# A change to a kernel

A Trainium2 kernel in raw Bass. Each change is traced through the code before it is run; then its result is given, and at the end why.

## The inputs

From the reference program:

~~~python
kernel_name = 'mk_adj_ffn_d1_adj_r2_0653f6'
~~~

The reference program's inputs, by name, type and shape:

~~~text
x: float32 [8, 1024, 128]
adj: float32 [8, 1024, 1024]
L0_gnn_w_se: float32 [3, 128]
L0_gnn_b_se: float32 [3]
L0_gnn_conv1_w: float32 [128, 128, 1]
L0_gnn_bn1_g: float32 [128]
L0_gnn_bn1_b: float32 [128]
L0_gnn_bn1_m: float32 [128]
L0_gnn_bn1_v: float32 [128]
L0_gnn_conv2_w: float32 [128, 128, 17]
L0_gnn_bn2_g: float32 [128]
L0_gnn_bn2_b: float32 [128]
L0_gnn_bn2_m: float32 [128]
L0_gnn_bn2_v: float32 [128]
L0_gnn_w_msg: float32 [128, 128]
L0_gnn_b_msg: float32 [128]
L0_gnn_w_ih: float32 [384, 256]
L0_gnn_b_ih: float32 [384]
L0_gnn_w_hh: float32 [384, 128]
L0_gnn_b_hh: float32 [384]
L0_ffn_attention_mask: float32 [8, 1, 1, 2048]
L0_ffn_wr: float32 [128, 1]
L0_ffn_br: float32 [1]
L0_ffn_w1: float32 [128, 512]
L0_ffn_b1: float32 [512]
L0_ffn_w2: float32 [512, 128]
L0_ffn_b2: float32 [128]
~~~

## The kernel

This version passes the check below. Parts that the changes do not touch are left out, as marked.

~~~python
from contextlib import ExitStack
import numpy as np
import concourse.bass as bass
from concourse import mybir
F32 = mybir.dt.float32
F32R = mybir.dt.float32r
BF16 = mybir.dt.bfloat16
U32, I32 = mybir.dt.uint32, mybir.dt.int32
ALU = mybir.AluOpType
ACT = mybir.ActivationFunctionType
P = 128
B = 8
N = 1024
T = N // P
D = 128
HALF = 512
NH = N // HALF
TH = HALF // P
K2 = 17
KO = K2 // 2
# ... lines 21 to 27 stand in the diff
S = 3
EPS = 1e-5
KEEP = N // 2 - 1
NE, NA = 2, 4
NX = 4
ROW = 2 * D + 2
R_W, R_AT = 2 * D, 2 * D + 1
# ... lines 35 to 43 stand in the diff
def constants():
    c = np.zeros((P, N_CONST), np.float32)
    c[:, C_ID:C_ID + P] = np.eye(P)
    c[:, C_TRI:C_TRI + P] = np.tril(np.ones((P, P)), -1)
# ... lines 48 to 61 left out
V_BIH, V_BHH, V_F1, V_F2, V_BR, V_BSE, V_MSG = 8, 11, 14, 18, 19, 20, 21
V_WR = V_MSG + D
N_LOADED = V_WR + D
# ... lines 65 to 70 stand in the diff
N_W = W_F2
def rows_of_embedding(a):
    r = np.zeros((P,) + a.shape[1:], a.dtype)
# ... lines 74 to 77 left out
def lay_out(i):
    g = {k.split("_", 1)[1]: np.asarray(v) for k, v in i.items() if k.startswith("L0_")}
    vecs = [g["gnn_bn1_g"], g["gnn_bn1_b"], g["gnn_bn1_m"], g["gnn_bn1_v"],
            g["gnn_bn2_g"], g["gnn_bn2_b"], g["gnn_bn2_m"], g["gnn_bn2_v"],
            *g["gnn_b_ih"].reshape(3, D), *g["gnn_b_hh"].reshape(3, D),
            *g["ffn_b1"].reshape(HT, D), g["ffn_b2"], np.repeat(g["ffn_br"], P),
            rows_of_embedding(g["gnn_b_se"])]
    vec = np.concatenate([np.stack(vecs, 1), np.tile(g["gnn_b_msg"], (P, 1)),
                          np.tile(g["ffn_wr"].T, (P, 1))], 1)
    ih = g["gnn_w_ih"].reshape(3, D, 2, D).transpose(3, 0, 2, 1).reshape(D, 6 * D)
    hh = g["gnn_w_hh"].reshape(3, D, D).transpose(2, 0, 1).reshape(D, 3 * D)
    f2 = g["ffn_w2"].reshape(HT, P, D).transpose(1, 0, 2).reshape(P, HT * D)
# ... lines 90 to 96 stand in the diff
    with ctx:
        def sb(name, shape, dt=F32):
            return ctx.enter_context(nc.sbuf_tensor(name, shape, dt))
        def bank(name):
            return ctx.enter_context(nc.psum_tensor(name, [P, HALF], F32))
        def sem(name):
            return ctx.enter_context(nc.semaphore(name))
        def f32(ap):
            return ap.bitcast(F32)
# ... lines 106 to 110 left out
        vec = sb("vec", [P, N_VEC])
        def col(k, n=1):
            return vec[:, k:k + n]
# ... lines 114 to 124 stand in the diff
        st = sb("st", [P, 2, T, 6])
        psum, pdif, pvar, nmean = (sb(n, [P, T]) for n in ("psum", "pdif", "pvar", "nmean"))
# ... lines 127 to 131 left out
        xT = sb("xT", [P, 2, N])
        xTH = sb("xTH", [P, 2, N], F32R)
# ... lines 134 to 149 stand in the diff
        gn = sb("gn", [P, NH, HALF])
        E = tr
# ... lines 152 to 158 stand in the diff
             [xflat[:, (HT + j) * HALF:(HT + j + 1) * HALF] for j in range(2)] + [xT[:, 0, half_] for half_ in
                                                                                  (slice(0, HALF), slice(HALF, N))]]
        Y = wk[:, :].rearrange("p (q n) -> p q n", q=2)
        O = xn[:, :, :].rearrange("p (q c) d -> p q c d", q=2)
        R = sb("R", [P, 2, T, ROW])
# ... lines 164 to 178 stand in the diff
        C0, C1 = bank("C0"), bank("C1")
        Db, Mb, Nb, Cb = (D0, D1), (M0, M1), (N0, N1), (C0, C1)
        w_in, c2_in, cst_in = sem("w_in"), sem("c2_in"), sem("cst_in")
# ... lines 182 to 186 left out
        prep_pool, prep_dve = sem("prep_pool"), sem("prep_dve")
        wH_ok, wL_ok = sem("wH_ok"), sem("wL_ok")
# ... lines 189 to 198 stand in the diff
        part1, part2 = sem("part1"), sem("part2")
        stats2, rstd2_ok = sem("stats2"), sem("rstd2_ok")
        c2_ps, xcH_ok, xcL_ok = sem("c2_ps"), sem("xcH_ok"), sem("xcL_ok")
        d_ps, exp_ok, k_ps, A_ok, nm_ps = (sem("d_ps"), sem("exp_ok"), sem("k_ps"), sem("A_ok"),
                                           sem("nm_ps"))
# ... lines 204 to 206 left out
        q1_ok, q2_ok, d_ok, e_ok, o_ok = (sem("q1_ok"), sem("q2_ok"), sem("d_ok"), sem("e_ok"),
                                          sem("o_ok"))
        back_ps, x1_ok = sem("back_ps"), sem("x1_ok")
# ... lines 210 to 217 left out
        f1_ps, g_ok, f2_in = sem("f1_ps"), sem("g_ok"), sem("f2_in")
# ... lines 219 to 224 left out
        def wait(eng, s, b, per, k):
            v = b * per + k
            if not isinstance(v, int) or v > 0:
                eng.wait_ge(s, v)
# ... lines 229 to 236 left out
        def half(h):
            return slice(h * HALF, (h + 1) * HALF)
# ... lines 239 to 241 left out
        out_rows = out.rearrange("b n d -> (b n) d")
# ... lines 243 to 256 stand in the diff
                if b > 1:
                    sp.wait_ge(x_in[b % 2], 16 * (b // 2))
                sp.dma_start(xall[:, b % NX, :, :], x_v[b]).then_inc(x_in[b % 2], 16)
            def load_adj(b):
                sp.wait_ge(k_ps, NU * b)
                sp.dma_start(adjb[:, :, :], adj_v[b]).then_inc(adj_in, 16)
            def load_adj0(t0, t1, pieces):
                if pieces:
                    sp.wait_ge(wL_ok, pieces)
                sp.dma_start(adjb[:, t0:t1, :], adj_v[0][:, t0:t1]).then_inc(adj0_in, 16)
# ... lines 267 to 271 left out
            def load_sel(b):
                sp.wait_ge(sel_out[b % 2], 16 * T * (b // 2 + 1))
                if b == 0:
                    sp.wait_ge(blank_out, 16 * B)
                if b >= NXS:
                    o_ = b - NXS
                    sp.wait_ge(out_done[o_ % 2], 16 * TH * (o_ // 2 + 1))
                sp.dma_start(Xs[:, b % NXS, :, :], sel[b].rearrange("(c p) r -> p c r", p=P)).then_inc(
                    sel_in[b % NXS], 16)
            for h, landed in ((0, x0_in), (1, x_in[0])):
                hs = slice(h * TH, (h + 1) * TH)
                sp.dma_start(xall[:, 0, hs, :], x_v[0][:, hs]).then_inc(landed, 16)
            sp.dma_start(cst[:, :], const).then_inc(cst_in, 16)
            sp.dma_start(vec[:, 0:N_LOADED], vectors).then_inc(vec_in, 16)
            sp.dma_start(raw_w[:, 0:W_IH], weights[:, 0:W_IH]).then_inc(w_in, 16)
            sp.dma_start(raw_c2, conv2_w).then_inc(c2_in, 16)
            sp.dma_start(wmsg[:, :], weights[:, W_MSG:W_MSG + D]).then_inc(wmsg_in, 16)
# ... lines 289 to 299 stand in the diff
            for b in range(B):
# ... lines 301 to 303 left out
                        load_x(b + NX - 1)
# ... lines 305 to 311 stand in the diff
                load_sel(b)
            for q in range(2):
                sp.wait_ge(base_out[q], 16 * (B // 2))
                sp.wait_ge(out_done[q], 16 * TH * (B // 2))
        @block.gpsimd
        def _(pool):
            nc.gpsimd.memset(col(V_EXP, T), -0.5).then_inc(prep_pool, 1)
# ... lines 319 to 322 left out
            def statistics(b, k, stats, part, done, rs, nm):
                s_, per = st[:, k, :, :], 5
# ... lines 325 to 349 left out
            def products(b, q):
                pool.wait_ge(xn2_ok, b + 1)
                wait(pool, rank_ok, b - 1, T, T)
                for h in range(NH):
                    ts = slice(h * TH, (h + 1) * TH)
                    nc.gpsimd.tensor_tensor(W[:, half(h)].rearrange("p (t d) -> p t d", t=TH), R[:, q, ts, 0:D],
                                            wr.unsqueeze(1).broadcast_to([P, TH, D]), ALU.mult).then_inc(prod_ok, 1)
            def inv_std2():
                pool.wait_ge(agg, 2)
                nc.gpsimd.tensor_tensor(rstd2[:, B - 1, :], ve[:, :], col(V_EXP, T), ALU.pow).then_inc(rstd2_ok, 1)
            inv_std(0)
# ... lines 361 to 366 stand in the diff
                pool.wait_ge(prep_pool, 2 + 2 * n)
                nc.gpsimd.tensor_tensor(col(tt), col(tt), col(V_EXP), ALU.pow).then_inc(prep_pool, 1)
# ... lines 369 to 388 left out
            def rows_home(b, p):
                pool.wait_ge(base_out[p], 16 * (b // 2 + 1))
                for c in range(TH):
                    pool.wait_ge(O_ok, TH * b + c + 1)
                    at = Xs[:, b % NXS, c, R_AT:R_AT + 1].bitcast(U32)
# ... lines 394 to 420 stand in the diff
                    products(b - 1, 1 - q)
# ... lines 422 to 441 left out
        def _(act):
            def relu_conv1(b):
                for h in range(NH):
                    at = slice(PH + h * HALF // 2, PH + (h + 1) * HALF // 2)
# ... lines 446 to 471 stand in the diff
                    wait(act, sH_ok, b, NH, h + 1)
                    nc.scalar.activation(U[:, hs], f32(sH[:, hs]), ACT.Identity, bias=mask(U_ONE),
                                         scale=mask(U_HI)).then_inc(UV0_ok, 1)
                    nc.scalar.activation(V[:, hs], f32(sH[:, hs]), ACT.Identity, bias=mask(V_ONE),
                                         scale=mask(V_HI)).then_inc(UV0_ok, 1)
            def relu_msg(b):
                for h in range(NH):
                    wait(act, mb_ok, b, NH, h + 1)
# ... lines 480 to 497 stand in the diff
                    if t % TH == TH - 1:
                        i.then_inc(xn_ok, 1)
            def normalise2(b, q, ts):
                if ts[0] == 0:
                    wait(act, rstd2_ok, b, 1, 1)
                    wait(act, x1_ok, b, NH, NH)
# ... lines 504 to 506 left out
                for t in ts:
                    i = nc.scalar.activation(R[:, q, t, 0:D], xall[:, b % NX, t, :], ACT.Identity,
                                             bias=nmr2[:, b, t:t + 1], scale=rstd2[:, b, t:t + 1])
                if ts[-1] == T - 1:
                    i.then_inc(xn2_ok, 1)
# ... lines 512 to 517 stand in the diff
                    if b > 0 and u in N2_AT:
# ... lines 519 to 538 left out
            def gates(b, h):
# ... lines 540 to 542 left out
                nc.scalar.activation(ga[:, h, :], nh[:, :], ACT.Identity, bias=col(V_NHB),
                                     scale=0.5).then_inc(ga_ok, 1)
# ... lines 545 to 548 left out
            def candidate(b, h):
                wait(act, q2_ok, b, NH, h + 1)
                wait(act, back_ps, b - 1, NH, NH)
                nc.scalar.activation(gn[:, h, :], ga[:, h, :], ACT.Tanh, bias=col(V_BIH + 2)).then_inc(gn_ok, 1)
            nc.scalar.preload_act_table(ACT.Exp)
            act.wait_ge(w_in, 16)
            def hi_of_weights(n):
                raw, dst = PIECES[n]
# ... lines 557 to 578 stand in the diff
                exps(b)
# ... lines 580 to 589 left out
            def gelu(b, p, j):
# ... lines 591 to 593 left out
                nc.scalar.activation(g[p][j], up_banks[(HT * b + j) % LU][:, :], ACT.Gelu_apprx_tanh,
                                     bias=col(V_F1 + j)).then_inc(g_ok, 1)
# ... lines 596 to 624 left out
        def _(dve):
            TS, TT, STT = nc.vector.tensor_scalar, nc.vector.tensor_tensor, nc.vector.scalar_tensor_tensor
# ... lines 627 to 664 left out
            def parameters():
# ... lines 666 to 674 left out
                small(TS(col(V_GB, 2), col(V_GB, 2), 0.5, None, ALU.mult), False)
                small(TS(col(V_NHB), col(V_BHH + 2), 0.5, None, ALU.mult), False)
                assert n_dve == N_PARAM
            def lo_of_weights(n):
                raw, dst = PIECES[n]
                dve.wait_ge(wH_ok, n + 1)
# ... lines 681 to 690 stand in the diff
                    wait(dve, xT_ok, b, NH, h + 1)
# ... lines 692 to 707 stand in the diff
                STT(ga[:, h, :], tr[:, h, :], 1.0, ga[:, h, :], ALU.add, ALU.mult).then_inc(q1_ok, 1)
                wait(dve, q1_ok, b, NH, h + 1)
                wait(dve, gate_ps, b, 8, 4 * h + 4)
                TT(ga[:, h, :], ga[:, h, :], ni[:, :], ALU.add).then_inc(q2_ok, 1)
            def blend(b, h):
                wait(dve, d_ok, b, NH, h + 1)
                wait(dve, tz_ok, b, NH, h + 1)
                STT(ga[:, h, :], tz[:, h, :], 1.0, ga[:, h, :], ALU.add, ALU.mult).then_inc(e_ok, 1)
                wait(dve, e_ok, b, NH, h + 1)
                STT(gn[:, h, :], ga[:, h, :], 0.5, gn[:, h, :], ALU.mult, ALU.add).then_inc(o_ok, 1)
            def add_msg_bias(b):
                for h in range(NH):
                    wait(dve, m_ps, b, NH, h + 1)
                    if h == 0:
# ... lines 722 to 733 stand in the diff
                    wait(dve, UV0_ok, b, 2 * NH, 2 * h + 2)
                    STT(U[:, hs], f32(sL[:, hs]), mask(U_LO), f32(U[:, hs]), ALU.mult, ALU.add).then_inc(UV_ok, 1)
                    STT(V[:, hs], f32(sL[:, hs]), mask(V_LO), f32(V[:, hs]), ALU.mult, ALU.add).then_inc(UV_ok, 1)
            def state_to_nodes(b, bank_):
                for h in range(NH):
                    wait(dve, back_ps, b, NH, h + 1)
                    xs = xall[:, b % NX, h * TH:(h + 1) * TH, :]
                    TT(xs, xs, bank_[h][:, :].rearrange("p (t d) -> p t d", t=TH), ALU.add).then_inc(x1_ok, 1)
            def conv_sum(b, k):
                wait(dve, c2_ps, b, 2, k + 1)
                wait(dve, pre_ok, b, 2, k + 1)
                hs = half(k)
# ... lines 746 to 759 stand in the diff
                    wait(dve, nmH_ok, b, NH, h + 1)
                    TT(nmL[:, half(h)], Nb[h][:, :], f32(nmH[:, half(h)]), ALU.subtract).then_inc(nmL_ok, 1)
            def node_weights(b, q):
                wait(dve, prod_ok, b, NH, NH)
                nc.vector.tensor_reduce(wv[:, :], W[:, :].rearrange("p (t d) -> p t d", t=T), mybir.AxisListType.X,
                                        ALU.add).then_inc(dot_ok, 1)
                wait(dve, dot_ok, b, 1, 1)
# ... lines 767 to 773 stand in the diff
                    wait(dve, ridx_ok, b - 1, NH, NH)
                else:
                    TS(junk[:, k, 0:t * P], W[:, 0:t * P], w, None, ALU.is_ge, ALU.add,
                       accum_out=acc[:, 0, t:t + 1])
                TS(junk[:, k, t * P:N], W[:, t * P:], w, None, ALU.is_gt, ALU.add, accum_out=acc[:, 1, t:t + 1])
                i = STT(junk[:, k, N:], W[:, t * P:(t + 1) * P], w, tril, ALU.is_equal, ALU.mult,
                        accum_out=acc[:, 2, t:t + 1])
                i.then_inc(rank_ok, 1)
            def indices(b, q, h):
# ... lines 783 to 788 left out
                TT(ridx[:, q, ts], acc[:, 0, ts], acc[:, 1, ts], ALU.add).then_inc(ridx_ok, 1)
# ... lines 790 to 793 left out
            lo_of_weights(0)
# ... lines 795 to 823 stand in the diff
                    indices(b - 2, q, 1)
                conv_sum(b, 0)
                for u in range(NU):
# ... lines 827 to 935 left out
        def _(pe):
            MM, TR = nc.tensor.matmul, nc.tensor.transpose
            def three(out_, wgt, hi, lo, start, stop):
                MM(out_, wgt(0), hi, start=start, stop=False)
                MM(out_, wgt(0), lo, start=False, stop=False)
                return MM(out_, wgt(1), hi, start=False, stop=stop)
# ... lines 942 to 947 left out
            def conv1(b, q):
                wait(pe, q2_ok, b - 1, NH, 1)
                for h in range(NH):
                    wait(pe, xTL_ok, b, NH, h + 1)
                    three(Db[h][:, :], weight(W_C1), xTH[:, q, half(h)], xTL[:, q, half(h)],
                          True, True).then_inc(c1_ps, 1)
            def embedding(b, q):
                wait(pe, tz_ok, b - 1, NH, 1)
                for h in range(NH):
                    three(Mb[h][:, :], weight(W_SE), xTH[:, q, half(h)], xTL[:, q, half(h)],
                          True, True).then_inc(s_ps, 1)
            def messages(b, q):
                if b == 0:
# ... lines 961 to 996 stand in the diff
                    wait(pe, o_ok, b, NH, NH)
                    for k in range(TH):
                        i = TR(bank_[h][:, k * P:(k + 1) * P], gn[:, h, k * P:(k + 1) * P], ident)
                    i.then_inc(back_ps, 1)
            def row_of_weights(b, q, h, bank_):
# ... lines 1002 to 1006 left out
            def front(b, u):
                t, h = divmod(u, NH)
                if u == 0:
                    wait(pe, UV_ok, b, 2 * NH, 2 * NH)
                    if b == 0:
                        pe.wait_ge(adj0_in, 48)
                    else:
                        wait(pe, adj_in, b, 16, 0)
                    wait(pe, msg_ok, b, NH, NH)
                    wait(pe, s_ok, b, 2 * NH, 2 * NH)
# ... lines 1017 to 1029 stand in the diff
                    if b > 0 and u == row_at(b) + 1:
                        wait(pe, y2_ok, b, 2, 2)
                        for h in range(NH):
                            row_of_weights(b - 1, 1 - q, h, Cb[h])
                    if u == NU + 1 and not last:
                        wait(pe, exp_ok, b, NU, NU)
# ... lines 1036 to 1048 stand in the diff
                def wh(gate):
                    return weight(W_HH + gate * D)
                if isinstance(b, int) and b == 0:
                    pe.wait_ge(wL_ok, len(PIECES))
                if h == 0:
                    wait(pe, A_ok, b, NU, NU)
# ... lines 1055 to 1062 left out
            def gru_rest(b, h, q, parts, last):
                r, z, ni, nh, X, XC, NM, wi, wh = parts
# ... lines 1065 to 1074 left out
                three(r[:, :], wi(0, 1), *NM, False, True).then_inc(gate_ps, 1)
                three(z[:, :], wi(1, 1), *NM, False, True).then_inc(gate_ps, 1)
                three(ni[:, :], wi(2, 1), *NM, False, True).then_inc(gate_ps, 1)
            pe.wait_ge(cst_in, 16)
            nodes_to_features(0)
            pe.wait_ge(wL_ok, 1)
            def step(b, q, first, last):
                conv1(b, q)
# ... lines 1083 to 1092 stand in the diff
                    gru_rest(b, h, q, gru(b, h, q), last)
            over_batches(pe, step)
            def sel_to_features(b):
                pe.wait_ge(sel_in[b % NXS], 16 * (b // NXS + 1))
                if b == 0:
                    pe.wait_ge(q2_ok, NH * (B - 1) + 1)
# ... lines 1099 to 1170 left out
def kernel(**inputs):
# ... lines 1172 to 1175 left out
    vectors, weights, conv2_w = lay_out(inputs)
# ... lines 1177 to 1186 left out
~~~

## The check

Each version is built for the chip and then run in the instruction-level simulator with its race detector on. The run must end, and the outputs must be finite and agree with the reference within bounds. A version can fail by a data race, a semaphore race, a deadlock, NaN or inf, wrong values, a read of memory that it has not written, or a refusal by the build. The simulator fills memory that was never written with NaN and refuses most reads of bytes that still belong to an earlier tile.

## Change 1, to the kernel above

~~~diff
--- before.py
+++ after.py
@@ -21,7 +21,11 @@
 KE = KO + 1
 PAD = K2 // 2
 PH = PAD // 2
-LP = HALF + PAD
+LP = HALF + PAD + 2
+LZ = HALF + PAD + 1
+Q = HALF // 2
+LQ = Q + PH
+KQ = KO // 2
 HID = 4 * D
 HT = HID // D
 NU = T * NH
@@ -35,9 +39,8 @@
 NXS = 7
 LAG = 3
 W_AT, W_LAST = 11, 10
-SPLIT = 1
 N2_AT = (1, 2, 3, 5)
-EARLY = {3: 0, 5: 1, 7: 2}
+EARLY = {3: 0, 7: 1, 11: 2}
 C_ID, C_TRI, C_MASK = 0, P, 2 * P
 U_HI, U_LO, U_ONE, V_HI, V_LO, V_ONE = range(6)
 N_CONST = 2 * P + 6
@@ -65,6 +68,11 @@
 V_SC1, V_SC2, V_SH1, V_SH2, V_T1, V_T2, V_GB, V_NHB, V_EXP = (
     N_LOADED + k for k in (0, 1, 2, 3, 4, 5, 6, 8, 9))
 N_VEC = V_EXP + T
+T_S, T_SC, T_WEC, T_WOC = 0, KO, KO + KQ, KO + 2 * KQ
+T_WE = KO + 3 * KQ
+T_WO = T_WE + KE
+N_TAP = T_WO + KO
+N_SUM = T_WE
 W_C1, W_SE, W_MSG, W_IH = 0, D, 2 * D, 3 * D
 W_HH, W_F1 = W_IH + 6 * D, W_IH + 9 * D
 W_F2 = W_F1 + HID
@@ -90,7 +98,8 @@
     wall = np.concatenate([g["gnn_conv1_w"][:, :, 0].T, rows_of_embedding(g["gnn_w_se"]).T,
                            g["gnn_w_msg"].T, ih, hh, g["ffn_w1"], f2], 1)
     taps = g["gnn_conv2_w"].transpose(1, 2, 0)
-    conv2 = np.concatenate([taps[:, 0::2], taps[:, 1::2]], 1).reshape(D, K2 * D)
+    conv2 = np.concatenate([taps[:, 0:K2 - 1:4], taps[:, 2:K2 - 1:4], taps[:, K2 - 1:],
+                            taps[:, 1::4], taps[:, 3::4]], 1).reshape(D, K2 * D)
     return vec, wall, conv2
 def build(nc, x, adj, vectors, weights, conv2_w, const, out):
     ctx = ExitStack()
@@ -114,11 +123,10 @@
         bmsg = col(V_MSG, D)
         wr = col(V_WR, D)
         wall = sb("wall", [P, 2, N_W], F32R)
-        wc2 = sb("wc2", [P, 2, (KO + K2) * D], F32R)
+        wc2 = sb("wc2", [P, 2, N_TAP * D], F32R)
         def weight(at):
             return lambda k: wall[:, k, at:at + D]
         xall = sb("xall", [P, NX, T, D])
-        wf2 = sb("wf2", [P, HT, D])
         wmsg = sb("wmsg", [P, D])
         adjb = sb("adjb", [P, T, N])
         xn = sb("xn", [P, T, D])
@@ -134,16 +142,14 @@
         xTL = sb("xTL", [P, 2, N], F32R)
         wk = sb("wk", [P, N])
         hab = sb("hab", [P, 2, LP])
-        bH = sb("bH", [P, LP], F32R)
-        bL = sb("bL", [P, LP], F32R)
-        ef = sb("ef", [P, 4, LP], F32R)
-        sH = sb("sH", [P, N], F32R)
-        sL = sb("sL", [P, N], F32R)
+        zR = sb("zR", [P, 2, 2, 3, LQ], F32R)
         U = sb("U", [P, N], F32R)
         V = sb("V", [P, N], F32R)
-        xc = ef[:, :, PH:PH + HALF]
-        nmH, nmL = sH, sL
+        zflat = zR[:, :, :, :, :].rearrange("p k z r m -> p k (z r m)")
+        xc = zflat[:, :, 6 * LQ - N:]
+        nmH, nmL = V, U
         msgF = sb("msgF", [P, T, D])
+        wf2 = msgF[:, 0:HT, :]
         tr = sb("tr", [P, NH, HALF])
         tz = sb("tz", [P, NH, HALF])
         ga = sb("ga", [P, NH, HALF])
@@ -152,7 +158,7 @@
         A = [tz[:, 0, :], tz[:, 1, :], ga[:, 0, :], ga[:, 1, :]]
         flat = adjb[:, :, :].rearrange("p t n -> p (t n)")
         raw_w, raw_c2 = flat[:, 0:N_W], flat[:, N_W:N_W + K2 * D]
-        raw_s = flat[:, N_W + K2 * D:N_W + (K2 + KO) * D]
+        raw_s = flat[:, N_W + K2 * D:N_W + (K2 + N_SUM) * D]
         Xs = flat[:, 0:NXS * TH * ROW].rearrange("p (s c r) -> p s c r", s=NXS, c=TH)
         xflat = xall[:, :, :, :].rearrange("p s t d -> p (s t d)")
         g = [[xflat[:, j * HALF:(j + 1) * HALF] for j in range(HT)],
@@ -164,15 +170,21 @@
         W = sb("W", [P, N])
         junk = sb("junk", [P, 2, N + P], BF16)
         efF = junk[:, :, :].rearrange("p k n -> p (k n)").bitcast(F32)
-        eF, fF = efF[:, 0:HALF], efF[:, HALF:N + 1]
+        eF, fF = efF[:, 0:LZ], efF[:, LP:LP + LZ]
+        scratch = tr[:, :, :].rearrange("p h n -> p (h n)")
+        EF1 = scratch[:, 0:2 * LQ]
+        EF3 = EF1
+        EF2 = xn[:, :, :].rearrange("p t d -> p (t d)")[:, 0:2 * LQ]
+        C1S = scratch[:, N - Q:N]
         G1 = tz[:, 0, :]
+        GS = (tz[:, 1, :], ga[:, 1, :])
         acc = sb("acc", [P, 3, T])
         wv = sb("wv", [P, T])
         blank = sb("blank", [1, ROW])
         ridx = sb("ridx", [P, 2, T], U32)
         sel = [nc.dram_tensor(f"sel{b}", (HALF, ROW), F32).ap() for b in range(B)]
         N_PARAM = 10
-        T0_TAPS, T0_FREE = N_W // N, -(-(N_W + (K2 + KO) * D) // N)
+        T0_TAPS, T0_FREE = N_W // N, -(-(N_W + (K2 + N_SUM) * D) // N)
         D0, D1 = bank("D0"), bank("D1")
         M0, M1 = bank("M0"), bank("M1")
         N0, N1 = bank("N0"), bank("N1")
@@ -189,10 +201,10 @@
         stats1, rstd_ok, xn_ok = sem("stats1"), sem("rstd_ok"), sem("xn_ok")
         mom1, mom2, agg = sem("mom1"), sem("mom2"), sem("agg")
         xT_ps, xT_ok, xTH_ok, xTL_ok = sem("xT_ps"), sem("xT_ok"), sem("xTH_ok"), sem("xTL_ok")
-        sum_w = sem("sum_w")
-        c1_ps, ab_ok, bH_ok, bL_ok = sem("c1_ps"), sem("ab_ok"), sem("bH_ok"), sem("bL_ok")
-        ef_ok, efH_ok, efL_ok = sem("ef_ok"), sem("efH_ok"), sem("efL_ok")
-        g1_ps, g1_ok, pre_ok, y2_ok = sem("g1_ps"), sem("g1_ok"), sem("pre_ok"), sem("y2_ok")
+        sum_w, pair_w = sem("sum_w"), sem("pair_w")
+        c1_ps, ab_ok, z_ok, zH_ok, zL_ok = sem("c1_ps"), sem("ab_ok"), sem("z_ok"), sem("zH_ok"), sem("zL_ok")
+        p1_ps, c1s_ok, g1_ok, gs_ok = sem("p1_ps"), sem("c1s_ok"), sem("g1_ok"), sem("gs_ok")
+        cc_ps, pre_ok, y2_ok = sem("cc_ps"), sem("pre_ok"), sem("y2_ok")
         s_ps, s_ok, sH_ok, sL_ok = sem("s_ps"), sem("s_ok"), sem("sH_ok"), sem("sL_ok")
         UV0_ok, UV_ok = sem("UV0_ok"), sem("UV_ok")
         m_ps, mb_ok, msg_ok = sem("m_ps"), sem("mb_ok"), sem("msg_ok")
@@ -243,14 +255,33 @@
         def scattered(q, b):
             wait_sel, wait_base = 16 * T * (b // 2), 16 * (b // 2)
             return (sel_out[q], wait_sel), (base_out[q], wait_base)
-        PIECES = [(raw_w[:, 0:W_IH], wall[:, :, 0:W_IH]), (raw_c2, wc2[:, :, KO * D:]),
-                  (raw_s, wc2[:, :, 0:KO * D]), (raw_w[:, W_IH:], wall[:, :, W_IH:])]
+        def taps(at, n):
+            return slice(at * D, (at + n) * D)
+        PIECES = [(raw_w[:, 0:W_IH], wall[:, :, 0:W_IH]),
+                  (raw_s[:, taps(T_S, T_WEC)], wc2[:, :, taps(T_S, T_WEC)]),
+                  (raw_s[:, taps(T_WEC, 2 * KQ)], wc2[:, :, taps(T_WEC, 2 * KQ)]),
+                  (raw_c2, wc2[:, :, taps(T_WE, K2)]), (raw_w[:, W_IH:], wall[:, :, W_IH:])]
+        TAPS_IN = 4
+        RAW_E, RAW_LAST, RAW_O = raw_c2[:, taps(0, KO)], raw_c2[:, taps(KO, 1)], raw_c2[:, taps(KE, KO)]
+        ZB, ZEF1, ZE, ZEF2, ZF, ZEF3 = range(1, 7)
+        NZ = 6
+        EF1_AT, E_AT, F_AT, EF2_AT, EF3_AT = range(1, 6)
+        def phase(ap, s, n=LQ):
+            return ap[:, s:s + 2 * n - 1:2]
+        def odd_row(z):
+            return zR[:, :, z, 0, :]
+        def diff_rows(z):
+            return zflat[:, :, (3 * z + 1) * LQ:(3 * z + 3) * LQ]
         def parity(ap, k):
             return ap.rearrange("p (m two) -> p two m", two=2)[:, k, :]
         def xc_parity(k, p):
-            return ef[:, k:k + 2, PH:PH + HALF].rearrange("p h (m two) -> p h two m", two=2)[:, :, p, :]
-        def in_halves(ap):
-            return ap.rearrange("p (h m) -> p h m", h=NH)
+            return xc[:, k, :].rearrange("p (r s two) -> p two s r", s=2, two=2)[:, p, :, :]
+        def x_parity(ap, p):
+            return ap.rearrange("p (r s two) -> p two s r", s=2, two=2)[:, p, :, :]
+        def phases(ap):
+            return ap.rearrange("p (s r) -> p s r", s=2)
+        def on_phases(ap):
+            return ap.unsqueeze(1).broadcast_to([P, 2, Q])
         @block.sync
         def _(sp):
             def load_x(b):
@@ -289,11 +320,10 @@
             load_x(1)
             sp.dma_start(raw_w[:, W_IH:], weights[:, W_IH:N_W]).then_inc(w2_in, 16)
             load_adj0(T0_FREE, T, 0)
-            load_adj0(T0_TAPS, T0_FREE, 3)
-            load_adj0(0, T0_TAPS, 4)
+            load_adj0(T0_TAPS, T0_FREE, TAPS_IN)
+            load_adj0(0, T0_TAPS, TAPS_IN + 1)
             for b in range(2, NX):
                 load_x(b)
-            sp.dma_start(wf2[:, :, :], weights[:, N_W:].rearrange("p (j d) -> p j d", d=D)).then_inc(f2_in, 16)
             sp.wait_ge(blank_ok, 2)
             for b in range(B):
                 sp.dma_start(sel[b][HALF - 1:HALF, :], blank[:, :]).then_inc(blank_out, 16)
@@ -305,7 +335,10 @@
                 if b < B - 1:
                     load_adj(b + 1)
             sp.wait_ge(k_ps, NU * B)
-            for b in range(NXS):
+            load_sel(0)
+            sp.wait_ge(nm_ps, NU * B)
+            sp.dma_start(wf2[:, :, :], weights[:, N_W:].rearrange("p (j d) -> p j d", d=D)).then_inc(f2_in, 16)
+            for b in range(1, NXS):
                 load_sel(b)
             store_base(B - 1)
             for b in range(NXS, B):
@@ -361,6 +394,11 @@
             nc.gpsimd.memset(blank[:, 0:R_AT], 0.0).then_inc(blank_ok, 1)
             nc.gpsimd.iota(blank[:, R_AT:R_AT + 1].bitcast(I32), [[1, 1]], base=B * N,
                            channel_multiplier=0).then_inc(blank_ok, 1)
+            pool.wait_ge(c2_in, 16)
+            nc.gpsimd.tensor_tensor(raw_s[:, taps(T_WEC, KQ)], RAW_E[:, 0:KQ * D], RAW_E[:, KQ * D:],
+                                    ALU.add).then_inc(pair_w, 1)
+            nc.gpsimd.tensor_tensor(raw_s[:, taps(T_WOC, KQ)], RAW_O[:, 0:KQ * D], RAW_O[:, KQ * D:],
+                                    ALU.add).then_inc(pair_w, 1)
             pool.wait_ge(vec_in, 16)
             for n, (vv, tt) in enumerate(((V_V1, V_T1), (V_V2, V_T2))):
                 nc.gpsimd.tensor_scalar(col(tt), col(vv), EPS, None, ALU.add).then_inc(prep_pool, 1)
@@ -394,27 +432,44 @@
                     nc.gpsimd.indirect_dma_start(
                         out_rows, bass.IndirectOffsetOnAxis(ap=at, axis=0), O[:, p, c, :], None,
                         bounds_check=B * N - 1, oob_is_err=False).then_inc(out_done[p], 16)
+            def phase_differences(ef, z):
+                nc.gpsimd.tensor_tensor(ef[:, 0:LQ], phase(z, 0), phase(z, 1), ALU.subtract)
+                nc.gpsimd.tensor_tensor(ef[:, LQ:2 * LQ], phase(z, 2), phase(z, 1), ALU.subtract).then_inc(z_ok, 1)
+            def differences_of_b(b):
+                wait(pool, ab_ok, b, NH, NH)
+                wait(pool, q1_ok, b - 1, NH, NH)
+                phase_differences(EF1, hab[:, 1, :])
             def differences(b):
-                wait(pool, ab_ok, b, NH, NH)
                 if b > 1:
                     pool.wait_ge(rank_ok, T * (b - 2) + T - 3)
                 a, bb = hab[:, 0, :], hab[:, 1, :]
-                nc.gpsimd.tensor_tensor(eF, a[:, PH:PH + HALF], bb[:, PH:PH + HALF],
-                                        ALU.subtract).then_inc(ef_ok, 1)
-                nc.gpsimd.tensor_tensor(fF, a[:, PH:PH + HALF + 1], bb[:, PH - 1:PH + HALF],
-                                        ALU.subtract).then_inc(ef_ok, 1)
-            def residual(b, q):
-                wait(pool, g1_ok, b, 1, 1)
-                wait(pool, sL_ok, b, NH, NH)
-                for k in range(2):
-                    nc.gpsimd.tensor_tensor(wk[:, half(k)], G1, parity(xT[:, q, :], k), ALU.add).then_inc(pre_ok, 1)
+                nc.gpsimd.tensor_tensor(eF, a[:, 0:LZ], bb[:, 0:LZ], ALU.subtract).then_inc(z_ok, 1)
+                nc.gpsimd.tensor_tensor(fF, a[:, 1:LZ + 1], bb[:, 0:LZ], ALU.subtract).then_inc(z_ok, 1)
+            def differences_of_e(b):
+                wait(pool, z_ok, b, 5, E_AT)
+                wait(pool, xT_ps, b, NH, NH)
+                phase_differences(EF2, eF)
+            def differences_of_f(b):
+                wait(pool, z_ok, b, 5, F_AT)
+                wait(pool, zL_ok, b, NZ, ZEF1)
+                phase_differences(EF3, fF)
+            def residual(b, q, k):
+                if k == 0:
+                    wait(pool, sL_ok, b, NH, NH)
+                wait(pool, gs_ok, b, 2, k + 1)
+                nc.gpsimd.tensor_tensor(phases(wk[:, half(k)]), phases(GS[k]), x_parity(xT[:, q, :], k),
+                                        ALU.add).then_inc(pre_ok, 1)
             def step(b, q, first, last):
+                differences_of_b(b)
                 differences(b)
                 if not first:
                     state_less_candidate(b - 1, 1, 1 - q)
+                differences_of_e(b)
+                differences_of_f(b)
+                residual(b, q, 0)
                 if not last:
                     statistics1(b + 1)
-                residual(b, q)
+                residual(b, q, 1)
                 if not first:
                     statistics2(b - 1)
                     row_numbers(b - 1, 1 - q)
@@ -446,26 +501,31 @@
                     wait(act, c1_ps, b, NH, h + 1)
                     nc.scalar.activation(hab[:, :, at], Db[h][:, :].rearrange("p (m two) -> p two m", two=2),
                                          ACT.Relu, bias=col(V_SH1), scale=col(V_SC1)).then_inc(ab_ok, 1)
-                    nc.scalar.activation(bH[:, at], parity(Db[h][:, :], 1), ACT.Relu, bias=col(V_SH1),
-                                         scale=col(V_SC1)).then_inc(bH_ok, 1)
-            def hi_of_differences(b):
-                wait(act, ef_ok, b, 2, 1)
-                nc.scalar.activation(ef[:, 0, PH:PH + HALF], eF, ACT.Copy).then_inc(efH_ok, 1)
-                wait(act, ef_ok, b, 2, 2)
-                nc.scalar.activation(ef[:, 1, PH - 1:PH + HALF], fF, ACT.Copy).then_inc(efH_ok, 1)
-            def embed(b):
-                for h in range(NH):
-                    wait(act, s_ps, b, NH, h + 1)
-                    if h == 0:
-                        wait(act, xcL_ok, b - 1, 2, 2)
-                    nc.scalar.activation(wk[0:64, half(h)], Mb[h][0:64, :], ACT.Identity,
-                                         bias=vec[0:64, V_BSE:V_BSE + 1]).then_inc(s_ok, 1)
-                    nc.scalar.activation(wk[64:P, half(h)], Mb[h][64:P, :], ACT.Square,
-                                         bias=vec[64:P, V_BSE:V_BSE + 1]).then_inc(s_ok, 1)
+            def hi_of_odd(b, z, src, ready, n, per):
+                wait(act, ready, b, per, n)
+                if src is fF:
+                    wait(act, p1_ps, b, 2, 1)
+                nc.scalar.activation(odd_row(z)[:, 0, :], phase(src, 1), ACT.Copy).then_inc(zH_ok, 1)
+            def hi_of_pair(b, z, src, n):
+                wait(act, z_ok, b, 5, n)
+                if n == EF3_AT:
+                    wait(act, p1_ps, b, 2, 2)
+                nc.scalar.activation(diff_rows(z)[:, 0, :], src, ACT.Copy).then_inc(zH_ok, 1)
+            def embed(b, q, h):
+                wait(act, s_ps, b, NH, h + 1)
+                if h == 0:
+                    wait(act, xcL_ok, b - 1, 2, 2)
+                nc.scalar.activation(wk[0:64, half(h)], Mb[h][0:64, :], ACT.Identity,
+                                     bias=vec[0:64, V_BSE:V_BSE + 1]).then_inc(s_ok, 1)
+                nc.scalar.activation(wk[64:P, half(h)], Mb[h][64:P, :], ACT.Square,
+                                     bias=vec[64:P, V_BSE:V_BSE + 1]).then_inc(s_ok, 1)
+            def embed_hi(b, q):
+                sH = xTH[:, 1 - q, :]
                 for h in range(NH):
                     wait(act, s_ok, b, 2 * NH, 2 * h + 2)
                     nc.scalar.activation(sH[:, half(h)], wk[:, half(h)], ACT.Copy).then_inc(sH_ok, 1)
-            def distance_hi(b):
+            def distance_hi(b, q):
+                sH = xTH[:, 1 - q, :]
                 wait(act, d_ps, b - 1, NU, NU)
                 for h in range(NH):
                     hs = half(h)
@@ -480,18 +540,19 @@
                     m = msgF[:, h * TH:(h + 1) * TH, :]
                     nc.scalar.activation(m, m, ACT.Relu).then_inc(msg_ok, 1)
             def common_part(b):
-                wait(act, g1_ps, b, 1, 1)
-                wait(act, e_ok, b - 1, NH, 1)
-                nc.scalar.activation(G1, C0[:, :], ACT.Identity, bias=col(V_SH2), scale=col(V_SC2)).then_inc(g1_ok, 1)
+                wait(act, p1_ps, b, 2, 1)
+                nc.scalar.activation(C1S, N0[:, 0:Q], ACT.Identity, bias=col(V_SH2),
+                                     scale=col(V_SC2)).then_inc(c1s_ok, 1)
             def conv_hi(b, k):
                 wait(act, y2_ok, b, 2, k + 1)
                 wait(act, c2_ps, b, 2, 2)
-                nc.scalar.activation(xc_parity(0, k), in_halves(wk[:, half(k)]), ACT.Relu).then_inc(xcH_ok, 1)
+                nc.scalar.activation(xc_parity(0, k), phases(wk[:, half(k)]), ACT.Relu).then_inc(xcH_ok, 1)
             def row_of_weights(b, h, bank_):
                 wait(act, wt_ps, b, NH, h + 1)
                 nc.scalar.activation(W[:, half(h)], bank_[:, :], ACT.Copy).then_inc(W_ok, 1)
             def normalise(b):
                 wait(act, rstd_ok, b, 1, 1)
+                wait(act, zL_ok, b - 1, NZ, ZEF2)
                 for t in range(T):
                     i = nc.scalar.activation(xn[:, t, :], xall[:, b % NX, t, :], ACT.Identity,
                                              bias=nmr[:, t:t + 1], scale=rstd[:, t:t + 1])
@@ -512,6 +573,8 @@
             def exps(b):
                 for u in range(NU):
                     wait(act, d_ps, b, NU, u + 1)
+                    if u == 0:
+                        wait(act, zL_ok, b, NZ, ZEF3)
                     wait(act, A_ok, b, NU, u + 1 - NE)
                     nc.scalar.activation(E[:, u % NE, :], Db[u % NH][:, :], ACT.Exp,
                                          scale=-1.0).then_inc(exp_ok, 1)
@@ -557,22 +620,30 @@
                 nc.scalar.activation(dst[:, 0], raw, ACT.Copy).then_inc(wH_ok, 1)
             hi_of_weights(0)
             copy_xT(0, 0)
-            act.wait_ge(c2_in, 16)
+            act.wait_ge(sum_w, 2)
             hi_of_weights(1)
-            act.wait_ge(sum_w, 1)
+            act.wait_ge(pair_w, 2)
             hi_of_weights(2)
+            hi_of_weights(3)
             act.wait_ge(prep_dve, N_PARAM)
             def step(b, q, first, last):
                 relu_conv1(b)
+                hi_of_odd(b, 0, hab[:, 1, :], ab_ok, NH, NH)
                 if not first:
                     candidate(b - 1, 1)
-                hi_of_differences(b)
+                hi_of_pair(b, 0, EF1, EF1_AT)
+                embed(b, q, 0)
+                hi_of_odd(b, 1, eF, z_ok, E_AT, 5)
+                embed(b, q, 1)
+                common_part(b)
+                embed_hi(b, q)
+                hi_of_pair(b, 1, EF2, EF2_AT)
+                hi_of_odd(b, 0, fF, z_ok, F_AT, 5)
+                hi_of_pair(b, 0, EF3, EF3_AT)
                 if first:
                     act.wait_ge(w2_in, 16)
-                    hi_of_weights(3)
-                embed(b)
-                common_part(b)
-                distance_hi(b)
+                    hi_of_weights(4)
+                distance_hi(b, q)
                 relu_msg(b)
                 if not last:
                     normalise(b + 1)
@@ -681,10 +752,7 @@
                 TT(dst[:, 1], raw, f32(dst[:, 0]), ALU.subtract).then_inc(wL_ok, 1)
             def zero_pads():
                 nc.vector.memset(acc[:, 0, 0:1], 0.0)
-                for hb in (f32(bH[:, :]), f32(bL[:, :]), hab[:, 0, :], hab[:, 1, :],
-                           *(f32(ef[:, k, :]) for k in range(4))):
-                    nc.vector.memset(hb[:, 0:PH], 0.0)
-                    i = nc.vector.memset(hb[:, PH + HALF:], 0.0)
+                i = nc.vector.memset(hab[:, :, :], 0.0)
                 small(i, False)
             def lo_of_xT(b, q):
                 for h in range(NH):
@@ -692,16 +760,21 @@
                     wait(dve, xTH_ok, b, NH, h + 1)
                     TT(xTL[:, q, half(h)], xT[:, q, half(h)], f32(xTH[:, q, half(h)]),
                        ALU.subtract).then_inc(xTL_ok, 1)
-            def lo_of_b(b):
-                wait(dve, ab_ok, b, NH, NH)
-                wait(dve, bH_ok, b, NH, NH)
-                at = slice(PH, PH + HALF)
-                TT(bL[:, at], hab[:, 1, at], f32(bH[:, at]), ALU.subtract).then_inc(bL_ok, 1)
-            def lo_of_differences(b):
-                wait(dve, efH_ok, b, 2, 1)
-                TT(ef[:, 2, PH:PH + HALF], eF, f32(ef[:, 0, PH:PH + HALF]), ALU.subtract).then_inc(efL_ok, 1)
-                wait(dve, efH_ok, b, 2, 2)
-                TT(ef[:, 3, PH - 1:PH + HALF], fF, f32(ef[:, 1, PH - 1:PH + HALF]), ALU.subtract).then_inc(efL_ok, 1)
+            def lo_of_odd(b, z, src, n):
+                wait(dve, zH_ok, b, NZ, n)
+                TT(odd_row(z)[:, 1, :], phase(src, 1), f32(odd_row(z)[:, 0, :]), ALU.subtract).then_inc(zL_ok, 1)
+            def lo_of_pair(b, z, src, n):
+                wait(dve, zH_ok, b, NZ, n)
+                TT(diff_rows(z)[:, 1, :], src, f32(diff_rows(z)[:, 0, :]), ALU.subtract).then_inc(zL_ok, 1)
+            def common_of_b(b):
+                wait(dve, p1_ps, b, 2, 2)
+                wait(dve, c1s_ok, b, 1, 1)
+                STT(phases(G1), phases(C0[:, :]), col(V_SC2), on_phases(C1S), ALU.mult, ALU.add).then_inc(g1_ok, 1)
+            def common_added(b, k):
+                wait(dve, cc_ps, b, 2, k + 1)
+                wait(dve, g1_ok, b, 1, 1)
+                cc = (N0[:, Q:2 * Q], N1[:, 0:Q])[k]
+                STT(phases(GS[k]), on_phases(cc), col(V_SC2), phases(G1), ALU.mult, ALU.add).then_inc(gs_ok, 1)
             def new_gate(b, h):
                 ni = D0 if h == 0 else N0
                 wait(dve, tr_ok, b, NH, h + 1)
@@ -722,12 +795,14 @@
                         wait(dve, nm_ps, b - 1, NU, NU)
                     TT(msgF[:, h * TH:(h + 1) * TH, :], Db[h][:, :].rearrange("p (t d) -> p t d", t=TH),
                        bmsg.unsqueeze(1).broadcast_to([P, TH, D]), ALU.add).then_inc(mb_ok, 1)
-            def distance_lo(b):
+            def distance_lo(b, q):
+                sH, sL = xTH[:, 1 - q, :], xTL[:, 1 - q, :]
                 for h in range(NH):
                     hs = half(h)
                     wait(dve, sH_ok, b, NH, h + 1)
                     TT(sL[:, hs], wk[:, hs], f32(sH[:, hs]), ALU.subtract).then_inc(sL_ok, 1)
-            def distance_operands(b):
+            def distance_operands(b, q):
+                sL = xTL[:, 1 - q, :]
                 for h in range(NH):
                     hs = half(h)
                     wait(dve, sL_ok, b, NH, h + 1)
@@ -746,14 +821,16 @@
                 STT(wk[:, hs], (C1, C0)[k][:, :], col(V_SC2), wk[:, hs], ALU.mult, ALU.add).then_inc(y2_ok, 1)
             def conv_lo(b, k):
                 wait(dve, xcH_ok, b, 2, k + 1)
-                STT(xc_parity(2, k), in_halves(wk[:, half(k)]), 0.0, f32(xc_parity(0, k)), ALU.max,
+                STT(xc_parity(1, k), phases(wk[:, half(k)]), 0.0, f32(xc_parity(0, k)), ALU.max,
                     ALU.subtract).then_inc(xcL_ok, 1)
             def weigh(b, u):
                 wait(dve, exp_ok, b, NU, u + 1)
                 wait(dve, k_ps, b, NU, u + 1)
                 wait(dve, nm_ps, b, NU, u + 1 - NA)
                 if u == 0:
-                    wait(dve, pre_ok, b, 2, 2)
+                    wait(dve, gs_ok, b, 2, 2)
+                if u in (1, 3):
+                    wait(dve, pre_ok, b, 2, (u + 1) // 2)
                 TT(A[u % NA], E[:, u % NE, :], Mb[u % NH][:, :], ALU.mult).then_inc(A_ok, 1)
             def lo_of_nmp(b):
                 for h in range(NH):
@@ -767,7 +844,7 @@
                 TS(R[:, q, :, R_W], wv[:, :], col(V_BR), None, ALU.add).then_inc(w_ok, 1)
             def rank(b, q, t):
                 w, k = R[:, q, t, R_W:R_W + 1], t % 2
-                dve.wait_ge(efL_ok, 2 * min(B, b + 2 + (t > 4 and b < B - 2)))
+                dve.wait_ge(zL_ok, NZ * min(B, b + 2 + (t > 4 and b < B - 2)))
                 wait(dve, rank_ok, b, T, t - 1)
                 if t == 0:
                     wait(dve, W_ok, b, NH, NH)
@@ -795,29 +872,41 @@
             lo_of_xT(0, 0)
             parameters()
             dve.wait_ge(c2_in, 16)
-            TT(raw_s, raw_c2[:, 0:KO * D], raw_c2[:, KE * D:], ALU.add).then_inc(sum_w, 1)
+            sums = raw_s[:, taps(T_S, KO)]
+            TT(sums, RAW_E, RAW_O, ALU.add).then_inc(sum_w, 1)
+            dve.wait_ge(sum_w, 1)
+            TT(raw_s[:, taps(T_SC, KQ)], sums[:, 0:KQ * D], sums[:, KQ * D:], ALU.add).then_inc(sum_w, 1)
             lo_of_weights(1)
             lo_of_weights(2)
+            lo_of_weights(3)
             def step(b, q, first, last):
                 if not first:
                     new_gate(b - 1, 1)
-                lo_of_b(b)
+                lo_of_odd(b, 0, hab[:, 1, :], ZB)
+                lo_of_pair(b, 0, EF1, ZEF1)
+                add_msg_bias(b)
+                lo_of_odd(b, 1, eF, ZE)
+                if not first:
+                    blend(b - 1, 1)
+                lo_of_pair(b, 1, EF2, ZEF2)
+                common_of_b(b)
+                lo_of_odd(b, 0, fF, ZF)
+                lo_of_pair(b, 0, EF3, ZEF3)
+                distance_lo(b, q)
+                common_added(b, 0)
+                if first:
+                    lo_of_weights(4)
+                else:
+                    state_to_nodes(b - 1, Mb)
+                distance_operands(b, q)
                 if not last:
                     dve.wait_ge(x_in[1 - q], (b + q) * 8 + 16)
                     moments1(b + 1)
-                add_msg_bias(b)
-                if first:
-                    lo_of_weights(3)
-                else:
-                    blend(b - 1, 1)
-                lo_of_differences(b)
-                distance_lo(b)
                 if not first:
-                    state_to_nodes(b - 1, Nb)
                     if last:
                         rank(b - 2, q, 5)
                     moments2(b - 1)
-                distance_operands(b)
+                common_added(b, 1)
                 if last:
                     rank(b - 2, q, 6)
                     rank(b - 2, q, 7)
@@ -961,36 +1050,50 @@
                     pe.wait_ge(wmsg_in, 16)
                 for h in range(NH):
                     wait(pe, ab_ok, b, NH, h + 1)
-                    wait(pe, bH_ok, b, NH, h + 1)
                     for k in range(TH):
                         o_ = Db[h][:, k * P:(k + 1) * P]
                         i = MM(o_, xT[:, q, tile(h, k)], wmsg[:, :], start=True, stop=True)
                     i.then_inc(m_ps, 1)
-            def conv_taps(bank_, at, hi, lo, ks, start, stop):
-                for k in ks:
-                    cols = slice(k, k + HALF)
-                    w = at if k < KO else KO
-                    i = three(bank_, lambda v: wc2[:, v, (w + k) * D:(w + k + 1) * D], hi[:, cols], lo[:, cols],
-                              start and k == ks[0], stop and k == ks[-1])
+            def conv_taps(out_, ws, z, row):
+                for k, w in enumerate(ws):
+                    cols = slice(k, k + Q)
+                    i = three(out_, lambda v: wc2[:, v, w * D:(w + 1) * D], zR[:, 0, z, row, cols],
+                              zR[:, 1, z, row, cols], k == 0, k == len(ws) - 1)
                 return i
             def conv_common(b):
                 if b == 0:
-                    pe.wait_ge(wL_ok, 3)
-                wait(pe, bL_ok, b, 1, 1)
+                    pe.wait_ge(wL_ok, 2)
+                wait(pe, zL_ok, b, NZ, ZB)
+                wait(pe, q2_ok, b - 1, NH, 2)
                 wait(pe, tz_ok, b - 1, NH, 2)
-                conv_taps(C0[:, :], 0, bH, bL, range(KE), True, True).then_inc(g1_ps, 1)
-            def conv_even(b, ks):
-                wait(pe, efL_ok, b, 2, 1)
-                i = conv_taps(C1[:, :], KO, ef[:, 0, :], ef[:, 2, :], ks, ks[0] == 0, ks[-1] == KO)
-                if ks[-1] == KO:
-                    i.then_inc(c2_ps, 1)
+                sums = range(T_SC, T_SC + KQ)
+                conv_taps(N0[:, 0:Q], (*sums, T_WE + KO), 0, 0).then_inc(p1_ps, 1)
+                wait(pe, zL_ok, b, NZ, ZEF1)
+                conv_taps(C0[:, 0:Q], (*range(T_S, T_S + KQ), T_WE + KO), 0, 1)
+                conv_taps(C0[:, Q:2 * Q], range(T_S + KQ, T_S + KO), 0, 2).then_inc(p1_ps, 1)
+            def conv_even_common(b):
+                wait(pe, c1s_ok, b, 1, 1)
+                wait(pe, zL_ok, b, NZ, ZE)
+                conv_taps(N0[:, Q:2 * Q], (*range(T_WEC, T_WEC + KQ), T_WE + KO), 1, 0).then_inc(cc_ps, 1)
+            def conv_even(b):
+                wait(pe, zL_ok, b, NZ, ZEF2)
+                conv_taps(C1[:, 0:Q], (*range(T_WE, T_WE + KQ), T_WE + KO), 1, 1)
+                conv_taps(C1[:, Q:2 * Q], range(T_WE + KQ, T_WE + KO), 1, 2).then_inc(c2_ps, 1)
             def conv_odd(b):
-                wait(pe, g1_ok, b, 1, 1)
-                wait(pe, efL_ok, b, 2, 2)
-                for k in range(KO):
-                    if k in EARLY:
-                        front(b, EARLY[k])
-                    i = conv_taps(C0[:, :], KO + KE, ef[:, 1, :], ef[:, 3, :], (k,), k == 0, k == KO - 1)
+                wait(pe, zL_ok, b, NZ, ZF)
+                n = 0
+                for out_, at, row in ((N1[:, 0:Q], T_WOC, 0), (C0[:, 0:Q], T_WO, 1), (C0[:, Q:2 * Q], T_WO + KQ, 2)):
+                    if row == 1:
+                        i.then_inc(cc_ps, 1)
+                        wait(pe, g1_ok, b, 1, 1)
+                        wait(pe, zL_ok, b, NZ, ZEF3)
+                    for k in range(KQ):
+                        if n in EARLY:
+                            front(b, EARLY[n])
+                        n += 1
+                        cols = slice(k, k + Q)
+                        i = three(out_, lambda v: wc2[:, v, (at + k) * D:(at + k + 1) * D], zR[:, 0, 0, row, cols],
+                                  zR[:, 1, 0, row, cols], k == 0, k == KQ - 1)
                 i.then_inc(c2_ps, 1)
             def state_back(b, bank_):
                 for h in range(NH):
@@ -1017,13 +1120,14 @@
                 if u >= NH:
                     wait(pe, exp_ok, b, NU, u + 1 - NH)
                 MM(Db[h][:, :], U[:, t * P:(t + 1) * P], V[:, half(h)], start=True, stop=True).then_inc(d_ps, 1)
+                if u == 0:
+                    wait(pe, x1_ok, b - 1, NH, NH)
                 if u >= NH:
                     wait(pe, A_ok, b, NU, u + 1 - NH)
                 for k in range(TH):
                     i = TR(Mb[h][:, k * P:(k + 1) * P], adjb[:, h * TH + k, t * P:(t + 1) * P], ident)
                 i.then_inc(k_ps, 1)
             def adjacency(b, q, last):
-                wait(pe, x1_ok, b - 1, NH, NH)
                 for u in range(LAG, NU + LAG):
                     if u < NU:
                         front(b, u)
@@ -1036,13 +1140,15 @@
                         nodes_to_features(b + 1)
                     v = u - LAG
                     t, h = divmod(v, NH)
+                    if t == 0:
+                        wait(pe, gs_ok, b, 2, h + 1)
                     wait(pe, A_ok, b, NU, v + 1)
                     MM(Nb[h][:, :], msgF[:, t, :], A[v % NA], start=t == 0, stop=t == T - 1).then_inc(nm_ps, 1)
             def gru(b, h, q):
                 r, z, ni, nh = (M0, M1, D0, D1) if h == 0 else (C0, C1, N0, N1)
                 hs = half(h)
                 X = (xTH[:, q, hs], xTL[:, q, hs])
-                XC = (xc[:, h, :], xc[:, 2 + h, :])
+                XC = (xc[:, 0, hs], xc[:, 1, hs])
                 NM = (nmH[:, hs], nmL[:, hs])
                 def wi(gate, part):
                     return weight(W_IH + (2 * gate + part) * D)
@@ -1083,10 +1189,11 @@
                 embedding(b, q)
                 messages(b, q)
                 conv_common(b)
-                conv_even(b, range(0, SPLIT))
+                conv_even_common(b)
                 if not first:
-                    state_back(b - 1, Nb)
-                conv_even(b, range(SPLIT, KE))
+                    wait(pe, s_ok, b, 2 * NH, 2 * NH)
+                    state_back(b - 1, Mb)
+                conv_even(b)
                 conv_odd(b)
                 adjacency(b, q, last)
                 for h in range(NH):
~~~

### Trace

1. Hunks in order.
   - Constants: LP=522, LZ=521, Q=256, LQ=260, KQ=4, EARLY={3:0,7:1,11:2}.
   - Tap indices: T_SC=8, T_WEC=12, T_WOC=16, T_WE=20, T_WO=29, N_TAP=37. `lay_out` reorders taps.
   - Buffers: `zR` replaces bH/bL/ef. sH/sL move into xTH/xTL slot 1-q. nmH/nmL become V/U, and wf2 becomes part of msgF. EF1/EF3/C1S lie in tr, EF2 in xn, GS in tz/ga.
   - Semaphores: z_ok, zH_ok, zL_ok, p1_ps, c1s_ok, gs_ok, cc_ps, pair_w. PIECES grows to five.
   - Queues: all five engines reorder their steps, `state_back` moves to Mb, and the x1_ok wait moves into `front`.

2. Space, in bytes per partition. Growth: wc2 +12288, zR +12480, hab +16. Removed: bH/bL 4160, ef 8320, sH/sL 8192, wf2 2048. Net +2064.
   - Printed totals: wall 16384, wc2 37888, xall 16384, wmsg 512, adjb 32768, xn 4096, st 384, xT/xTH/xTL 24576, wk 4096, hab 4176, zR 12480, U/V 8192, msgF 4096, tr/tz/ga/gn 16384, R 16512, W 4096, junk 4608, vec 1176. With blank 1032, acc, wv, ridx and the four statistics at 320, and constants 1048 if held whole, this is about 211208.
   - The Trainium skill (SBUF) gives about 208 KiB = 212992 usable. Roughly 1.8 KB remains for unseen small buffers such as rstd2. It is tight, and the missing lines prevent closing the sum exactly.

3. Does the raw weight staging fit in adjb? 2048+2176+20·128=6784 of 8192, so T0_FREE=7. Tile 7 starts at 7168 and may load freely. Tiles 2..6 wait wL_ok 4, which follows pieces 0..3. Tiles 0..1 wait 5. Three loads give 48, as `pe.wait_ge(adj0_in, 48)` expects.

4. Weight sums. Raw order is 0,4,8,12 | 2,6,10,14 | 16 | 1,5,9,13 | 3,7,11,15. `TT(sums, RAW_E, RAW_O...)` pairs 0+1, 4+5 and so on. T_SC adds its halves after `dve.wait_ge(sum_w, 1)`. Pool fills slots 12..15 and 16..19 after c2_in. ACT waits sum_w 2 and pair_w 2 before reading them. All staged slots have a writer.

5. `conv_common` waits only wL_ok 2, yet uses `T_WE + KO`=28, held in piece 3. Is slot 28 written? The following `wait(pe, zL_ok, b, NZ, ZB)` needs `lo_of_odd`, queued on VectorE after `lo_of_weights(3)`, which itself waited wH_ok 4. VectorE is strict FIFO and the Trainium skill (VectorE) says the next op starts only once the pipe is empty. The increment therefore follows both writes. T_WEC is covered the same way.

6. Algebra at r=0 and r=255. `phase` with s=2 reads 2..520, within LZ=521. fF reads a up to index 521, within 522. Window k=4 ends at column 259 of 260. Output m=2r needs (Te+To)p1+Te(p0-p1); m=2r+1 needs the common part plus To(p2-p1). Row 1 uses the even taps, plus tap 16 for b and e; row 2 the odd taps. WE uses e, WO uses f, and S uses b. `x_parity` and `xc_parity` place n=4r+2s+two, matching `phases`. Pads are zero from the memset of hab before ACT passes prep_dve.

7. Counts. Pool raises z_ok for EF1, e, f, EF2, EF3: 1..5, matching the AT constants. ACT and VectorE both go ZB, ZEF1, ZE, ZEF2, ZF, ZEF3: 1..6. For b=1 the values run 6+1..6+6. At b=7, ZEF3 is 48.

8. zR reuse. fF's row 0 overwrites b's row 0: `wait(act, p1_ps, b, 2, 1)` covers the PE reads. EF3 rows wait p1_ps 2. xc starts at 536 and overlaps z=0 row 2 and all of z=1; `conv_hi` waits c2_ps 2. The next batch's z writes follow ab_ok, hence conv1(b+1), which PE runs after gru(b); matmuls complete in program order by the Trainium skill (TensorE).

9. Scratch reuse.
   - EF1 over tr waits q1_ok NH of b-1. EF3 waits zL ZEF1.
   - C1S at 768..1023 is disjoint from EF1's 0..519, and ACT has passed q2_ok in `candidate`.
   - E at u=0 waits ZEF3, which VectorE reaches after `common_of_b`.
   - EF2 over xn waits xT_ps; `normalise(b+1)` waits zL ZEF2 of b.
   - eF/fF over junk: ranks wait NZ·min(...), and Pool waits rank_ok. At b=1 no rank has run yet, so no rank wait is needed, and ab_ok(1) follows conv_odd(0), which needed ZEF3.

10. xTH/xTL slot 1-q holds batch b-1, last read by gru(b-1). `embed_hi` follows s_ps(b), later on PE. `copy_xT(b+1)` follows transposes that come after front(b,0), which waits UV_ok. U/V as nmL/nmH: all 16 distance matmuls precede the last message matmuls with LAG=3, and the next U/V writes come after PE has finished gru.

11. PSUM.
   - N0's lower half is read by ACT, then PE writes the upper half after c1s_ok. Its start clears bits in the bank, but the lower group is finished and its data stays.
   - C0's two groups run one after the other; conv_odd's C0 rows wait g1_ok.
   - N0/N1 are reused by adjacency only after gs_ok h+1. Prior N0/N1 reads are covered by q2_ok 2.
   - Mb in state_back waits s_ok 4(b+1), and front(b,0) waits x1_ok before its transpose. Each STT has at most one PSUM input.

12. Does A overwrite G1/GS early? A[0] waits gs_ok 2, A[1] waits pre_ok 1, A[3] waits pre_ok 2, so tz0, tz1 and ga1 are free. GS1's earlier use ends with blend(b-1,1), whose o_ok PE waits for in state_back before it raises the back_ps that VectorE waits for in state_to_nodes, ahead of `common_added(b,1)`.

13. Cycle search at a middle step. PE front(b,0) sits inside row 0 of conv_odd and needs UV_ok and x1_ok. VectorE issues both before `common_added(b,1)`, which needs cc_ps 2. state_back needs o_ok, from a blend placed before ZEF2. Pool's residual 0 needs gs_ok 1 and sL_ok, both before moments1; residual 1 follows statistics1, whose moments precede. front(b,2) needs weigh(0), which needs gs_ok 2, c2_ps 1 and pre_ok 1; all are reachable, as C1 is finished in conv_even. For b=0, lo_of_weights(4) waits ACT's fifth hi, issued after EF3. No cycle appears.

14. wf2 in msgF loads after nm_ps 16·8=128, the last msgF read. load_sel(0), issued ahead of it behind the k_ps wait, depends on early ranks and on the blank rows.

15. Forecast: a pass. The riskiest new access is slot 28 read under wL_ok 2, closed by the zL_ok wait behind VectorE's order. Remaining doubt lies in the tight space total, unseen users of the removed buffers, and rounding that could disturb ranks.

Verdict before the run: it passes the check (chance of passing: 79 in 100).

### Result

The version passed the check. It also gave the right result on a Trainium2 chip.

## Why change 1 passed

A near version failed with a data race:

~~~text
PsumBankConflict: PSUM bank conflict (core 0): PE WRITE(N0) and the earlier Activation READ(N0) both use PSUM bank 4, partitions 0-31, and nothing orders them: the earlier instruction is Activation instruction #18 and engine PE is only synchronized with Activation instructions through #15.
Prior Instruction I-1068 : ACT Activation wait:S[p1_ps]>=1 out=[dt.float32@tr_set+768:[[1024, 128], [1, 256]]] in=[dt.float32@N0_set:[[512, 128], [1, 256]], dt.float32@vec_set+280:[[294, 128], [1, 1]], dt.float32@vec_set+278:[[294, 128], [1, 1]], 0] func=ActivationFunctionType.Identity  update:S[c1s_ok]++1
[cut]
~~~

From that version to this one:

~~~diff
--- before.py
+++ after.py
@@ -828,4 +828,6 @@
                 wait(dve, k_ps, b, NU, u + 1)
                 wait(dve, nm_ps, b, NU, u + 1 - NA)
+                if u == 0:
+                    wait(dve, gs_ok, b, 2, 2)
                 if u in (1, 3):
                     wait(dve, pre_ok, b, 2, (u + 1) // 2)
@@ -1071,4 +1073,5 @@
                 conv_taps(C0[:, Q:2 * Q], range(T_S + KQ, T_S + KO), 0, 2).then_inc(p1_ps, 1)
             def conv_even_common(b):
+                wait(pe, c1s_ok, b, 1, 1)
                 wait(pe, zL_ok, b, NZ, ZE)
                 conv_taps(N0[:, Q:2 * Q], (*range(T_WEC, T_WEC + KQ), T_WE + KO), 1, 0).then_inc(cc_ps, 1)
~~~

The easiest place to break is bank N0. `conv_common` leaves a finished group in `N0[:, 0:Q]`. ScalarE's `common_part` reads it into `C1S`, then raises `c1s_ok`. `conv_even_common` then has TensorE write `N0[:, Q:2 * Q]`: other columns, but the same bank and quadrants. `wait(pe, c1s_ok, b, 1, 1)` makes that write follow the read.

The near version lacked this line. It also lacked the `gs_ok` wait in `weigh`, a VectorE wait that keeps `A[0]` off `G1` and does not order these two accesses. Its message names I-1068, which waits `p1_ps` >= 1, reads N0, writes `tr_set+768` and raises `c1s_ok`: exactly `common_part`. TensorE knew ScalarE only through #15, and the read is #18. The remaining wait, zL_ok at ZE, rests on `hi_of_odd(b, 1, eF, z_ok, E_AT, 5)`, which ScalarE issues before `embed(b, q, 1)` and `common_part`. Two embed activations and the read make those three later instructions.

The deciding rule is in the message ("both use PSUM bank 4, partitions 0-31, and nothing orders them"). The Trainium skill's PSUM page agrees: two engines collide per bank and quadrant even at disjoint columns. The near version on a chip: not run; by that page harm is likely. The later overwrite of N0 by adjacency is held by `wait(pe, gs_ok, b, 2, h + 1)`. This version also gave the right result on a chip.

The trace in hindsight. The forecast was right. Step 11 decided it: TensorE writes N0's upper half only after `c1s_ok`, the very order whose lack the near version's message reports.

Step 5 is false in "the next op starts only once the pipe is empty": the VectorE page says an op that is not held starts earlier, and that the drain is no visibility fence. At b = 0 no VectorE instruction lies between `lo_of_weights(3)` and the one that raises ZB, so the step rests on VectorE's queue order alone; the race detector raised nothing against it in the run that passed.

The recount of step 2 gives the same 2064 and 211208, leaving about 1,600 bytes. Step 2 rested on left-out buffers; the pass settles that the space suffices. It also settles, for the inputs checked, the doubt about rounding and ranks.

To carry over. When a change packs a second matmul group into other columns of a PSUM bank that another engine reads, check that a TensorE wait covers that read itself, not just an earlier instruction of the same engine.
